# A change to a kernel

A Trainium2 kernel in Tile. Each change is traced through the code before it is run; then its result is given, and at the end why.

## The inputs

From the reference program:

~~~python
kernel_name = 'mk_decoder_preln_d2_seqx_r4_78df49'
~~~

The reference program's inputs, by name, type and shape:

~~~text
x: float32 [8, 256, 512]
ctx_2048: float32 [8, 256, 512]
mask_BxS2_ik0: int32 [8, 256]
L0_attn_w_qkv: float32 [1536, 512]
L0_attn_w_out: float32 [512, 512]
L0_attn_w_c1: float32 [128, 512]
L0_attn_w_c2: float32 [1, 128]
L0_xattn_Wq: float32 [512, 512]
L0_xattn_bq: float32 [512]
L0_xattn_Wk: float32 [512, 512]
L0_xattn_bk: float32 [512]
L0_xattn_Wv: float32 [512, 512]
L0_xattn_bv: float32 [512]
L0_xattn_Wo: float32 [512, 512]
L0_xattn_bo: float32 [512]
L0_xattn_ln_gamma: float32 [512]
L0_xattn_ln_beta: float32 [512]
L0_xattn_residual_scale: float32 []
L0_ffn_gate_weight: float32 [64, 512]
L0_ffn_Wg: float32 [64, 352, 512]
L0_ffn_Wu: float32 [64, 352, 512]
L0_ffn_Wd: float32 [64, 512, 352]
L0_ffn_Sg: float32 [704, 512]
L0_ffn_Su: float32 [704, 512]
L0_ffn_Sd: float32 [512, 704]
L1_attn_in_proj_w: float32 [1284, 512]
L1_attn_conv_w: float32 [768, 4]
L1_attn_conv_b: float32 [768]
L1_attn_dt_bias: float32 [4]
L1_attn_A_log: float32 [4]
L1_attn_D: float32 [4]
L1_attn_norm_w: float32 [512]
L1_attn_out_proj_w: float32 [512, 512]
L1_xattn_gamma: float32 []
L1_ffn_Wr: float32 [512, 8]
L1_ffn_br: float32 [8]
L1_ffn_W1: float32 [512, 2048]
L1_ffn_b1: float32 [2048]
L1_ffn_W2: float32 [2048, 512]
L1_ffn_b2: float32 [512]
L1_ffn_A1: float32 [8, 16, 512]
L1_ffn_B1: float32 [8, 2048, 16]
L1_ffn_A2: float32 [8, 16, 2048]
L1_ffn_B2: float32 [8, 512, 16]
~~~

## The kernel

This version passes the check below. Parts that the changes do not touch are left out, as marked.

~~~python
from contextlib import ExitStack
import numpy as np
import concourse.bass as bass
from concourse import mybir
F32 = mybir.dt.float32
I32 = mybir.dt.int32
U32 = mybir.dt.uint32
U8 = mybir.dt.uint8
BF16 = mybir.dt.bfloat16
AF = mybir.ActivationFunctionType
ALU = mybir.AluOpType
AX = mybir.AxisListType
PSUM = bass.MemoryType.PSUM
DRAM = bass.MemoryType.DRAM
P = 128
B, S, D = 8, 256, 512
T = B * S
NT = T // P
HC = D // P
LN_EPS = 1e-5
HD = 32
SCALE = HD**-0.5
NEG = -1e30
E0, M0, CAP, TOPK, NG, TG = 64, 352, 192, 6, 8, 3
MS, MB = 704, 118
EXPERT_BLOCKS = ((0, 128), (128, 112), (240, 112))
NSLOT = E0 * CAP
NSC = NSLOT // P
BAD = 16384
NH1, NST = 4, 128
E1, F1, R1 = 8, 2048, 16
LORA = 2.0
CONST_W = {
# ... lines 34 to 37 left out
NORM_W = {"sel": 56, "spread": HC * P}
COL_W = {"bq": 4, "bk": 4, "conv_b": 6, "conv_w": 24, "norm_w": 4, "b1": 16, "end": 1}
ROW_W = {
# ... lines 41 to 43 left out
SMALL_W = {"gate": HC * E0, "wr": HC * E1, "wdt": HC * NH1}
FFN_W = {"a1": HC * P, "b2l": D}
def offsets(widths):
    at, out = 0, {}
    for name, w in widths.items():
        out[name] = (at, at + w)
        at += w
    return out
class Decoder:
    def __init__(self, ctx, tc, a, out):
        self.tc, self.nc, self.a, self.out = tc, tc.nc, a, out
        self.cpool = ctx.enter_context(tc.tile_pool(name="const", bufs=1))
        self.xpool = ctx.enter_context(tc.tile_pool(name="x", bufs=1))
        self.wpool = ctx.enter_context(tc.tile_pool(name="w", bufs=8))
        self.dram = ctx.enter_context(tc.tile_pool(name="dram", bufs=1, space=DRAM))
    def pool(self, name, bufs=2):
        return self.tc.tile_pool(name=name, bufs=bufs, reuse_waits="tile")
    def psum(self, name):
        return self.tc.tile_pool(name=name, bufs=1, space=PSUM, reuse_waits="tile")
    def bank(self, tag):
        return self.ps.tile([P, 512], F32, tag=tag, name=tag, bufs=4 if tag == "sc" else 2)
    def weight(self, src, n, w, rows=P):
        t = self.wpool.tile([P, 2048], F32, tag="w", name="w")
        v = t[:rows, : n * w].rearrange("p (n w) -> p n w", n=n)
        self.nc.sync.dma_start(v, src)
        return v
    def pin(self, ins):
        return self.tc.keep_in_program_order(ins)
    def mm(self, out, lhs, rhs, start=True, stop=True):
        self.pin(self.nc.tensor.matmul(out, lhs, rhs, start=start, stop=stop))
    def load_constants(self):
        nc, a = self.nc, self.a
        c = self.cpool.tile([P, sum(CONST_W.values())], F32, name="c_const")
# ... lines 77 to 80 left out
        for i in range(NT):
            t = self.xpool.tile([P, D], F32, name=f"x{i}")
            nc.sync.dma_start(t, a["x"][i * P : (i + 1) * P, :])
            self.x.append(t)
        c = self.cpool.tile([P, sum(COL_W.values())], F32, name="c_cols")
        nc.sync.dma_start(c, a["cols"])
        self.col = {k: c[:, lo:hi] for k, (lo, hi) in offsets(COL_W).items()}
        c = self.cpool.tile([P, sum(ROW_W.values())], F32, name="c_rows")
        nc.sync.dma_start(c, a["rows"].partition_broadcast(P))
        self.row = {k: c[:, lo:hi] for k, (lo, hi) in offsets(ROW_W).items()}
        c = self.cpool.tile([P, sum(SMALL_W.values())], F32, name="c_small")
        nc.sync.dma_start(c, a["small"])
        self.small = {k: c[:, lo:hi] for k, (lo, hi) in offsets(SMALL_W).items()}
        self.nhalf = self.cpool.tile([P, 16], F32, name="c_nhalf")
        nc.vector.memset(self.nhalf, -0.5)
    def stage_constants(self, pool, name, widths):
        c = pool.tile([P, sum(widths.values())], F32, name=name)
        self.nc.sync.dma_start(c, self.a[name])
        return {k: c[:, lo:hi] for k, (lo, hi) in offsets(widths).items()}
    def rsqrt(self, pool, v, eps, tag):
        nc = self.nc
        n = v.shape[1]
        e = pool.tile([P, n], F32, tag=tag + "e", name=tag + "e")
        nc.vector.tensor_scalar(e, v, eps, None, ALU.add)
        r = pool.tile([P, n], F32, tag=tag + "r", name=tag + "r")
        nc.gpsimd.tensor_tensor(r, e, self.nhalf[:, :n], ALU.pow)
        return r
    def layernorm(self, pool, src, dst=None):
        nc = self.nc
        st = pool.tile([P, 6], F32, tag="ln_st", name="ln_st")
        nc.vector.bn_stats(st, src)
        mv = pool.tile([P, 2], F32, tag="ln_mv", name="ln_mv")
        nc.vector.bn_aggr(mv, st)
        r = self.rsqrt(pool, mv[:, 1:2], LN_EPS, "ln")
        if dst is None:
            dst = pool.tile([P, D], F32, tag="xn", name="xn", bufs=3)
        nc.vector.tensor_scalar(dst, src, mv[:, 0:1], r, ALU.subtract, ALU.mult)
        return dst
    def transpose(self, src, dst, n=HC):
        nc = self.nc
        t = self.bank("pt")
        for c in range(n):
            nc.tensor.transpose(t[:, c * P : (c + 1) * P], src[:, c * P : (c + 1) * P], self.ident)
        nc.any.tensor_copy(dst, t[:, : n * P].rearrange("p (c t) -> p c t", c=n))
    def project(self, out, lhs, rhs, n=HC):
        for c in range(n):
            self.nc.tensor.matmul(out, lhs(c), rhs(c), start=c == 0, stop=c == n - 1)
    def nan_clean(self, pool, src, tag, late=False, bufs=2):
        nc = self.nc
        shape = list(src.shape)
        fin = pool.tile(shape, U8, tag="fin", name="fin")
        nc.vector.tensor_scalar(fin, src, 0.0, 0.0, ALU.mult, ALU.is_equal)
        pos = pool.tile(shape, F32, tag="pos", name="pos", bufs=1)
        nc.gpsimd.tensor_scalar(pos, src, 0.0, 1e4, ALU.max, ALU.min)
        got = pool.tile(shape, F32, tag=tag, name=tag, bufs=bufs)
        nc.vector.tensor_scalar(got, src, 0.0, -1e4, ALU.min, ALU.max)
        (nc.gpsimd if late else nc.vector).tensor_tensor(got, got, pos, ALU.add)
        nc.vector.copy_predicated(got, fin, src)
        return got
    def diag(self, pool, r, n, tag="dg"):
        d = pool.tile([P, n, P], F32, tag=tag, name=tag, bufs=3)
        self.nc.gpsimd.tensor_tensor(
            d,
            self.ident.unsqueeze(1).to_broadcast([P, n, P]),
            r.unsqueeze(2).to_broadcast([P, n, P]),
            ALU.mult,
        )
        return d
    def l0_attention(self):
        nc, a = self.nc, self.a
        LEAD = 10
        W = 3 * P // 2
# ... lines 153 to 157 left out
        head = lambda j: slice(j * HD, (j + 1) * HD)
        half = lambda h: slice(h * S, (h + 1) * S)
        pairs = [i ^ 1 for i in range(32)]
        with ExitStack() as ctx:
# ... lines 162 to 164 left out
            bank = lambda: ps.tile([P, D], F32, tag="mm", name="mm", bufs=2)
            identb = one.tile([P, P], BF16, name="identb")
            nc.vector.tensor_copy(identb, self.ident)
            minus = one.tile([P, HC, P], BF16, name="minus")
# ... lines 169 to 174 left out
            def product(terms):
                for n, (out, lhs, rhs) in enumerate(terms):
                    self.mm(out, lhs, rhs, start=n == 0, stop=n == len(terms) - 1)
            def open_mm(out, lhs, rhs, start, stop):
                self.pin(nc.tensor.matmul(out, lhs, rhs, start=start, stop=stop, skip_group_check=True))
            def normal(b):
                made[b]["xn"] = [self.layernorm(pool, self.x[2 * b + i]) for i in range(2)]
            def turn(b):
                xnT = pool.tile([P, HC, S], F32, tag="xnT", name="xnT")
                for i, xn in enumerate(made[b]["xn"]):
                    t = bank()
                    for c in range(HC):
                        blk = slice(c * P, (c + 1) * P)
                        self.pin(nc.tensor.transpose(t[:, blk], xn[:, blk], self.ident))
                    nc.scalar.copy(xnT[:, :, i * P : (i + 1) * P], t.rearrange("p (c t) -> p c t", c=HC))
                made[b]["xnT"] = xnT
            def features(b, name, o):
# ... lines 192 to 201 left out
                got = pool.tile([P, D], F32, tag=f"{name}{o}", name=f"{name}{o}", bufs=3)
                nc.scalar.copy(got, t)
                turned = pool.tile([P, D], F32, tag="turned", name="turned")
# ... lines 205 to 209 left out
            def values(b, i):
                t = bank()
                product([(t, made[b]["xnT"][:, c, i * P : (i + 1) * P], wv[:, c, :]) for c in range(HC)])
                v = made[b][f"v{i}"] = pool.tile([P, D], F32, tag=f"v{i}", name=f"v{i}", bufs=3)
                nc.scalar.copy(v, t)
            def step(n):
# ... lines 216 to 218 left out
                if b1 < B:
                    g, h = divmod(s1, 2)
                    q, k, o = made[b1][f"q{g // 2}"], made[b1][f"k{g // 2}"], g % 2 * S
                    sc = ps.tile([P, 2, D], F32, tag="s", name="s")
# ... lines 223 to 225 left out
                if 0 <= n and b2 < B:
# ... lines 227 to 229 left out
                    st = ps.tile([P, 2, D], F32, tag="st", name="st")
# ... lines 231 to 236 left out
                if b1 < B:
                    if s1 == 0:
                        made[b1]["m"] = pool.tile([P, 2, 4, HC], F32, tag="m", name="m", bufs=6)
                    g, h = divmod(s1, 2)
                    for j in (2 * h, 2 * h + 1):
                        for i, (lo, hi) in enumerate(((0, P), (P, P + W))):
                            seen = pool.tile([P, W], F32, tag="seen", name="seen")
# ... lines 244 to 249 left out
                if 0 <= n and b2 < B:
# ... lines 251 to 256 left out
                    if h == 1:
                        made[b2][g] = pool.tile([P, 4, W + P], F32, tag="e", name="e", bufs=3)
# ... lines 259 to 261 left out
            def split(b):
                parts = pool.tile([P, 2, P], BF16, tag="parts", name="parts")
# ... lines 264 to 266 left out
                for n in range(3):
                    at = cols[:, :, :, n : n + 3 * HC : 3]
                    nc.vector.tensor_copy(at, m)
                    if n < 2:
                        rest = pool.tile([P, 2, 4, HC], F32, tag="m", name="m", bufs=6)
# ... lines 272 to 274 left out
            def turn_maxima(b):
                t = ps.tile([P, 2 * D], BF16, tag="mm", name="mt", bufs=2)
                for i in range(2):
                    self.pin(nc.tensor.transpose(t[:, i * P : (i + 1) * P], made[b]["parts"][:, i, :], identb))
                mT = made[b]["mT"] = pool.tile([P, S], BF16, tag="mT", name="mT")
                nc.scalar.copy(mT, t[:, :S])
            def outputs(b, g, which):
                w = made[b]
                e = w[g]
                if which == "acc":
                    if g % 2 == 0:
                        w["acc"] = ps.tile([P, D], F32, tag="acc", name="acc")
                    first, o, lhs = g % 2 == 0, g % 2 * S, lambda i, j: w[f"v{i}"][:, (4 * g + j) * HD : (4 * g + j + 1) * HD]
                else:
                    if g == 0:
                        w["sums"] = ps.tile([P, S], F32, tag="sums", name="sums")
# ... lines 291 to 297 left out
                if which == "acc" and g % 2 == 1:
                    w[f"o{g // 2}"] = o = pool.tile([P, D], F32, tag=f"o{g // 2}", name=f"o{g // 2}")
                    nc.scalar.copy(o, w["acc"])
                if which == "sums" and g == 3:
                    w["r"] = r = pool.tile([P, S], F32, tag="r", name="r")
                    nc.vector.reciprocal(r, w["sums"])
            def divide(b, o):
                w = made[b]
                t = bank()
                for h in range(2):
                    g = 2 * o + h
                    self.mm(t[:, half(h)], spread[:, g * P : (g + 1) * P], w["r"])
                nc.vector.tensor_tensor(w[f"o{o}"], w[f"o{o}"], t, ALU.mult)
            def result(b, i):
                w = made[b]
                t = bank()
                product([
                    (t, w[f"o{c // 2}"][:, c % 2 * S + i * P : c % 2 * S + (i + 1) * P], wo[:, c, :])
                    for c in range(HC)
                ])
                x = self.x[2 * b + i]
                nc.vector.tensor_tensor(x, x, t, ALU.add)
# ... lines 320 to 329 left out
            for n in range(-16, 8 * B + 18):
                if n >= -LEAD:
                    step(n)
                for lag, which in ((2, "acc"), (3, "sums")):
                    p = n - lag
                    if p >= 0 and p < 8 * B and p % 2 == 1:
                        outputs(p // 8, p % 8 // 2, which)
                for d, work in between[n % 8]:
                    if 0 <= n // 8 + d < B:
                        work(n // 8 + d)
    def l0_cross(self, front):
# ... lines 341 to 344 left out
        LO, HI = float(np.exp(np.float32(-50.0))), float(np.exp(np.float32(50.0)))
        head = lambda j: slice(j * HD, (j + 1) * HD)
        half = lambda h: slice(h * S, (h + 1) * S)
        with ExitStack() as ctx:
            one = ctx.enter_context(self.pool("b0c", 1))
            pool = ctx.enter_context(self.pool("b0"))
            ps = ctx.enter_context(self.psum("b0p"))
            bank = lambda: ps.tile([P, D], F32, tag="mm", name="mm", bufs=2)
            res = one.tile([P, 1], F32, name="res")
            nc.vector.tensor_scalar(res, self.row["res"], 0.0, 0.3, ALU.max, ALU.min)
            mi = one.tile([P, 2 * B], I32, name="mi")
            nc.sync.dma_start(mi, a["maskT"])
            upper = one.tile([P, 2 * B], F32, name="upper")
            nc.vector.tensor_copy(upper, mi)
            nc.vector.tensor_scalar(upper, upper, 0.5, HI, ALU.is_gt, ALU.mult)
            nc.vector.tensor_scalar(upper, upper, LO, None, ALU.max)
            at = self.stage_constants(one, "norm", NORM_W)
            sel, spread = at["sel"], at["spread"]
            made = {b: {} for b in range(B)}
            moe = front(one, pool, bank)
            def product(terms):
                for n, (out, lhs, rhs) in enumerate(terms):
                    self.mm(out, lhs, rhs, start=n == 0, stop=n == len(terms) - 1)
            def context(b):
                made[b]["ct"] = []
                for c in range(HC // 2):
                    t = pool.tile([P, 2 * S], F32, tag="raw", name="raw")
                    nc.sync.dma_start(
                        t.rearrange("p (c t) -> p c t", c=2),
                        a["ctxT"][2 * c * P : 2 * (c + 1) * P, half(b)].rearrange("(c p) t -> p c t", p=P),
                    )
                    made[b]["ct"].append(self.nan_clean(pool, t, f"ct{c}", True, 1))
            def normal(b):
                made[b]["xn"] = [pool.tile([P, D], F32, tag="xn", name="xn", bufs=3) for _ in range(2)]
                for i, xn in enumerate(made[b]["xn"]):
                    self.layernorm(pool, self.x[2 * b + i], xn)
            def turn(b):
                xnT = pool.tile([P, HC, S], F32, tag="xnT", name="xnT", bufs=1)
                for i, xn in enumerate(made[b]["xn"]):
                    t = bank()
                    for c in range(HC):
                        blk = slice(c * P, (c + 1) * P)
                        self.pin(nc.tensor.transpose(t[:, blk], xn[:, blk], self.ident))
                    nc.scalar.copy(xnT[:, :, i * P : (i + 1) * P], t.rearrange("p (c t) -> p c t", c=HC))
                made[b]["xnT"] = xnT
            def features(b, name, o):
                w, bias = (wq, "bq") if name == "q" else (wk, "bk")
                t = bank()
                raw = pool.tile([P, 2 * S], F32, tag="raw", name="raw")
                for h in range(2):
                    n = 2 * o + h
                    if name == "q":
                        src = [made[b]["xnT"][:, c, :] for c in range(HC)]
                    else:
                        src = [made[b]["ct"][c // 2][:, half(c % 2)] for c in range(HC)]
                    product([(t[:, half(h)], w[:, c, n * P : (n + 1) * P], src[c]) for c in range(HC)])
                for h in range(2):
                    n = 2 * o + h
                    nc.scalar.activation(
                        raw[:, half(h)], t[:, half(h)], AF.Identity, bias=self.col[bias][:, n : n + 1]
                    )
                made[b][f"{name}{o}"] = self.nan_clean(pool, raw, f"{name}{o}", True)
            def values(b, i):
                t = bank()
                ct = made[b]["ct"]
                product([
                    (t, ct[c // 2][:, c % 2 * S + i * P : c % 2 * S + (i + 1) * P], wv[:, c, :])
                    for c in range(HC)
                ])
                raw = pool.tile([P, D], F32, tag="raw", name="raw")
                nc.vector.tensor_tensor(raw, t, self.row["bv"], ALU.add)
                made[b][f"v{i}"] = self.nan_clean(pool, raw, f"v{i}", True)
            def scores(b, s):
                g, kc = divmod(s, 2)
                w, o = made[b], g % 2 * S
                q, k = w[f"q{g // 2}"], w[f"k{g // 2}"]
                if kc == 0:
                    w["st"] = ps.tile([P, 4, 2, S], F32, tag="st", name="st")
                st = w["st"]
                for j in range(4):
                    self.mm(st[:, j, kc, :], k[head(j), o + kc * P : o + (kc + 1) * P], q[head(j), o : o + S])
                e = pool.tile([P, 4, S], F32, tag="e", name="e", bufs=3)
                nc.scalar.activation(e, st[:, :, kc, :], AF.Exp, scale=SCALE)
                low = pool.tile([P, 4, S], F32, tag="low", name="low", bufs=1)
                nc.vector.tensor_scalar(low, e, 1.0, LO, ALU.min, ALU.max)
                nc.vector.scalar_tensor_tensor(e, e, 1.0, low, ALU.max, ALU.mult)
                nc.vector.tensor_scalar(e, e, upper[:, 2 * b + kc : 2 * b + kc + 1], None, ALU.min)
                w[s] = e
            def outputs(b, s):
                g, kc = divmod(s, 2)
                w = made[b]
                e = w.pop(s)
                if s % 4 == 0:
                    w["acc"] = ps.tile([P, D], F32, tag="acc", name="acc")
                if s == 0:
                    w["sums"] = ps.tile([P, S], F32, tag="sums", name="sums")
                for j in range(4):
                    h = slice((4 * g + j) * HD, (4 * g + j + 1) * HD)
                    self.mm(w["acc"][head(j), half(g % 2)], w[f"v{kc}"][:, h], e[:, j, :], kc == 0, kc == 1)
                for j in range(4):
                    self.mm(w["sums"][head(j), :], sel[:, 24 - 8 * g : 56 - 8 * g], e[:, j, :], s == 0, s == 7)
                if s % 4 == 3:
                    w[f"o{g // 2}"] = o = pool.tile([P, D], F32, tag=f"o{g // 2}", name=f"o{g // 2}", bufs=2 - g // 2)
                    nc.scalar.copy(o, w["acc"])
                if s == 7:
                    w["r"] = r = pool.tile([P, S], F32, tag="r", name="r", bufs=1)
                    nc.scalar.copy(r, w["sums"])
                    nc.vector.scalar_tensor_tensor(r, r, 1e-8, r, ALU.mult, ALU.add)
                    nc.vector.reciprocal(r, r)
            def divide(b, o):
                w = made[b]
                t = bank()
                for h in range(2):
                    g = 2 * o + h
                    self.mm(t[:, half(h)], spread[:, g * P : (g + 1) * P], w["r"])
                nc.vector.tensor_tensor(w[f"o{o}"], w[f"o{o}"], t, ALU.mult)
            def result(b, i):
# ... lines 462 to 467 left out
                raw = pool.tile([P, D], F32, tag="raw", name="raw")
                nc.vector.tensor_tensor(raw, t, self.row["bo"], ALU.add)
                d = self.nan_clean(pool, raw, "d")
                mu = pool.tile([P, 1], F32, tag="mu", name="mu")
# ... lines 472 to 474 left out
                var = pool.tile([P, 1], F32, tag="var", name="var")
# ... lines 476 to 518 left out
    def l0_moe(self, outer):
        nc, a = self.nc, self.a
        xn_d = self.dram.tile([T, D], F32, name="xn_d")
        y_d = self.dram.tile([NSLOT, D], F32, name="y_d")
        keep = outer.enter_context(self.pool("c0k", 1))
        topw = keep.tile([P, NT, 8], F32, name="topw")
        read = keep.tile([P, TOPK, NT], I32, name="read")
        slots = keep.tile([P, NSC], I32, name="slots")
# ... lines 527 to 530 left out
        def combine(pool, b):
            for i in (2 * b, 2 * b + 1):
                for k in range(TOPK):
                    y = pool.tile([P, D], F32, tag="ye", name="ye", bufs=6)
                    nc.gpsimd.indirect_dma_start(
                        y, None, y_d, bass.IndirectOffsetOnAxis(ap=read[:, k, i : i + 1], axis=0)
                    )
                    nc.vector.scalar_tensor_tensor(
                        self.x[i], y, topw[:, i, k : k + 1], self.x[i], ALU.mult, ALU.add
                    )
        return combine
    def l0_front(self, one, pool, bank, xn_d, topw, read, slots):
# ... lines 543 to 546 left out
        for n, name in (("g", "Sg"), ("u", "Su")):
            for c in range(2):
                t = self.wpool.tile([P, 2048], F32, tag="w", name="w")
# ... lines 550 to 555 left out
        for m in range(4, n_m):
            sd.append(one.tile([P, D], F32, name=f"sd{m}")[: rows(m), :])
            nc.sync.dma_start(sd[m], a["Sd"][m * MB : m * MB + rows(m), :])
        maps = [self.dram.tile([NSLOT, 1], I32, name=f"map{k}_d") for k in range(2)]
        by_lane = lambda m: m.rearrange("(p i) o -> p (i o)", p=P)
        zero = one.tile([P, NSC], I32, name="zero")
# ... lines 562 to 564 left out
        tok = one.tile([P, NT], I32, name="tok")
        nc.gpsimd.iota(tok, [[P, NT]], base=0, channel_multiplier=1)
        token = one.tile([P, NT], F32, name="token")
        nc.vector.tensor_copy(token, tok)
        nc.vector.tensor_scalar(token, token, 1.0, None, ALU.add)
        cum = one.tile([P, E0], F32, name="cum")
        nc.vector.memset(cum, 0.0)
        late = one.tile([P, E0], F32, name="late")
        nc.vector.memset(late, 0.0)
        work = {}
        def normal(b):
            work[b] = {"xn": [self.layernorm(pool, self.x[2 * b + i]) for i in range(2)]}
            for i, xn in enumerate(work[b]["xn"]):
                nc.sync.dma_start(xn_d[(2 * b + i) * P : (2 * b + i + 1) * P, :], xn)
        def turn(b):
            xnT = work[b]["xnT"] = pool.tile([P, HC, S], F32, tag="mT", name="mT", bufs=1)
            for i, xn in enumerate(work[b]["xn"]):
                t = bank()
                for c in range(HC):
                    blk = slice(c * P, (c + 1) * P)
                    self.pin(nc.tensor.transpose(t[:, blk], xn[:, blk], self.ident))
                nc.scalar.copy(xnT[:, :, i * P : (i + 1) * P], t.rearrange("p (c t) -> p c t", c=HC))
        def route(b):
            w = work[b]
            gate = self.small["gate"].rearrange("p (c e) -> p c e", c=HC)
            t = bank()
            lo = t[:, : 2 * E0].rearrange("p (i e) -> p i e", i=2)
            for i in range(2):
                for c in range(HC):
                    self.mm(lo[:, i, :], w["xnT"][:, c, i * P : (i + 1) * P], gate[:, c, :], c == 0, c == HC - 1)
            w["topi"] = topi = pool.tile([P, 2, 8], F32, tag="topi", name="topi")
            w["sel"] = self.l0_choose(pool, lo, topw[:, 2 * b : 2 * b + 2, :], topi)
        def slot(b):
            w = work[b]
            t = bank()
            pos = pool.tile([P, 2, E0], F32, tag="pos_e", name="pos_e", bufs=1)
# ... lines 601 to 608 left out
            past = pool.tile([P, 2, E0], F32, tag="past", name="past", bufs=1)
# ... lines 610 to 615 left out
            hit = pool.tile([P, 4, S], F32, tag="low", name="hit", bufs=1)
# ... lines 617 to 622 left out
            both = pool.tile([P, 2, TOPK], F32, tag="both", name="both")
            nc.vector.tensor_reduce(both, hit, AX.X, ALU.add)
            code = pool.tile([P, 2, TOPK], I32, tag="code", name="code")
# ... lines 626 to 636 left out
        def lanes(code, shape, tag, n=P):
            new = lambda name: pool.tile(shape, I32, tag=tag + name, name=tag + name)[:n]
            lane, col, write, far = (new(name) for name in ("lane", "col", "write", "far"))
            nc.vector.tensor_scalar(lane, code, P - 1, None, ALU.bitwise_and)
            nc.vector.tensor_scalar(col, code, 7, P - 1, ALU.logical_shift_right, ALU.bitwise_and)
            nc.vector.scalar_tensor_tensor(write, lane, float(NSC), col, ALU.mult, ALU.add)
            nc.vector.tensor_scalar(far, code, BAD, None, ALU.bitwise_and)
            nc.vector.tensor_tensor(write, write, far, ALU.add)
            return write
        def last():
# ... lines 647 to 649 left out
            who = pool.tile([P, 1], F32, tag="who", name="who")
            nc.vector.tensor_reduce(who[:E0], t[:E0, P : 2 * P], AX.X, ALU.max)
            nc.vector.tensor_scalar(who[:E0], who[:E0], -1.0, None, ALU.add)
            tok = pool.tile([P, 1], I32, tag="whoi", name="whoi")
            nc.vector.tensor_copy(tok[:E0], who[:E0])
            at = pool.tile([P, 1], F32, tag="at", name="at")
            nc.vector.tensor_scalar(at[:E0], t[:E0, :1], float(CAP), float(BAD), ALU.is_lt, ALU.mult)
            nc.vector.tensor_scalar(at[:E0], at[:E0], self.col["end"][:E0], None, ALU.add)
            code = pool.tile([P, 1], I32, tag="whoc", name="whoc")
# ... lines 659 to 664 left out
            parts = [pool.tile([P, NSC], I32, tag=f"part{k}", name=f"part{k}", bufs=1) for k in range(2)]
# ... lines 666 to 668 left out
        def hidden(b, m):
            w = work[b]
            if m == 0:
                w["hT"] = pool.tile([P, n_m, S], F32, tag="hT", name="hT", bufs=1)
# ... lines 673 to 680 left out
            act = pool.tile([P, S], F32, tag="act", name="act")
            nc.scalar.activation(act[:n], t[:n, :S], AF.Silu)
            nc.vector.tensor_tensor(w["hT"][:n, m, :], act[:n], t[:n, S:], ALU.mult)
        def down(b, i):
            t = bank()
            for m in range(n_m):
                self.mm(t, work[b]["hT"][: rows(m), m, i * P : (i + 1) * P], sd[m], m == 0, m == n_m - 1)
            x = self.x[2 * b + i]
            nc.vector.tensor_tensor(x, x, t, ALU.add)
# ... lines 690 to 693 left out
    def softmax(self, pool, logits, n, tag):
        nc = self.nc
        m = pool.tile([P, 1], F32, tag=tag + "m", name=tag + "m")
        nc.vector.tensor_reduce(m, logits, AX.X, ALU.max, negate=True)
        e = pool.tile([P, n], F32, tag=tag + "x", name=tag + "x")
        s = pool.tile([P, 1], F32, tag=tag + "s", name=tag + "s")
        nc.scalar.activation(e, logits, AF.Exp, bias=m, accum_out=s)
        r = pool.tile([P, 1], F32, tag=tag + "r", name=tag + "r")
        nc.vector.reciprocal(r, s)
        nc.vector.tensor_scalar(e, e, r, None, ALU.mult)
        return e
    def l0_choose(self, pool, logits, topw, topi):
# ... lines 706 to 708 left out
        new = lambda tag, w, dt=F32: pool.tile([P, 2, w], dt, tag=tag, name=tag, bufs=1)
# ... lines 710 to 741 left out
        sel = new("sel", E0)
# ... lines 743 to 746 left out
    def l0_experts(self, pool, xn_d, slots, y_d):
        nc, a = self.nc, self.a
        state = {}
        def gather(pair, n):
            w = state.setdefault(pair, {})
            if n == 0:
                w["xgT"] = pool.tile([P, HC, 2 * CAP], F32, tag="xgT", name="xgT")
            xg = pool.tile([P, D], F32, tag="xg", name="xg", bufs=6)
            i = 3 * pair + n
            nc.gpsimd.indirect_dma_start(
                xg, None, xn_d, bass.IndirectOffsetOnAxis(ap=slots[:, i : i + 1], axis=0)
            )
            w[n] = xg
        def turn(pair, n):
            w = state[pair]
            t = self.bank("pt")
            for c in range(HC):
                blk = slice(c * P, (c + 1) * P)
                self.pin(nc.tensor.transpose(t[:, blk], w[n][:, blk], self.ident))
            nc.any.tensor_copy(w["xgT"][:, :, n * P : (n + 1) * P], t.rearrange("p (c t) -> p c t", c=HC))
        def load(pair, h):
            e = 2 * pair + h
            w = state[pair]
            w["g", h] = self.weight(a["Wg"][e].rearrange("p (c m) -> p c m", c=HC), HC, M0)
            w["u", h] = self.weight(a["Wu"][e].rearrange("p (c m) -> p c m", c=HC), HC, M0)
            t = self.wpool.tile([P, 2048], F32, tag="w", name="w")
            wd = w["d", h] = t[:, : 3 * D].rearrange("p (n w) -> p n w", n=3)
            nc.sync.dma_start(wd[:, 0, :], a["Wd"][e, :P, :])
            nc.sync.dma_start(wd[:112, 1:, :], a["Wd"][e, P:, :].rearrange("(c p) o -> p c o", p=112))
            w["a", h] = pool.tile([P, 3, CAP], F32, tag="aT", name="aT", bufs=4)
        def hidden(pair, h, m):
# ... lines 778 to 786 left out
            act = pool.tile([P, CAP], F32, tag="act", name="act", bufs=3)
            nc.scalar.activation(act[:n_m], ps[:n_m, :CAP], AF.Silu)
            nc.vector.tensor_tensor(w["a", h][:n_m, m, :], act[:n_m], ps[:n_m, S : S + CAP], ALU.mult)
        def first(pair, h):
            w = state[pair]
            ps = self.bank("mm")
            for m, (_, n_m) in enumerate(EXPERT_BLOCKS):
                self.mm(ps, w["a", h][:n_m, m, :P], w["d", h][:n_m, m, :], m == 0, m == 2)
            e = 2 * pair + h
            y = pool.tile([P, D], F32, tag="yo", name="yo", bufs=4)
            nc.any.tensor_copy(y, ps)
            nc.sync.dma_start(y_d[e * CAP : e * CAP + P, :], y)
        def last(pair):
# ... lines 800 to 807 left out
            y = pool.tile([P, D], F32, tag="yo", name="yo", bufs=4)
# ... lines 809 to 816 left out
        late = []
# ... lines 818 to 835 left out
    def l1_mamba(self, combine):
# ... lines 837 to 846 left out
        with ExitStack() as ctx:
# ... lines 848 to 850 left out
            bank = lambda tag: ps.tile([P, D], F32, tag=tag, name=tag, bufs=4 if tag == "sc" else 2)
            ea = one.tile([P, NH1], F32, name="ea")
            nc.scalar.activation(ea, self.row["A_log"], AF.Exp)
            made = {b: {} for b in range(B)}
            def product(terms):
                for n, (out, lhs, rhs) in enumerate(terms):
                    self.mm(out, lhs, rhs, start=n == 0, stop=n == len(terms) - 1)
            def normal(b):
                made[b]["xn"] = [self.layernorm(pool, self.x[2 * b + i]) for i in range(2)]
            def turn(b):
                xnT = made[b]["xnT"] = pool.tile([P, HC, S], F32, tag="xnT", name="xnT")
                for i, xn in enumerate(made[b]["xn"]):
                    t = bank("pt")
                    for c in range(HC):
                        blk = slice(c * P, (c + 1) * P)
                        self.pin(nc.tensor.transpose(t[:, blk], xn[:, blk], self.ident))
                    nc.scalar.copy(xnT[:, :, i * P : (i + 1) * P], t.rearrange("p (c t) -> p c t", c=HC))
            def convolve(b, o):
                w = made[b]
                if o == 0:
                    w["xbc"] = pool.tile([P, 6, S], F32, tag="xbc", name="xbc")
                    w["cin"] = pool.tile([P, 6, S + 3], F32, tag="cin", name="cin")
# ... lines 873 to 882 left out
                for h in range(2):
                    n = 2 * o + h
                    tap = lambda k: self.col["conv_w"][:, 4 * n + k : 4 * n + k + 1]
                    acc = pool.tile([P, S], F32, tag="acc", name="acc", bufs=3)
# ... lines 887 to 892 left out
            def gate(b, i):
                w = made[b]
                t = bank("mm")
                product([(t, w["xnT"][:, c, i * P : (i + 1) * P], wz[:, c, :]) for c in range(HC)])
                z = w["z", i] = pool.tile([P, D], F32, tag=f"z{i}", name=f"z{i}")
                nc.scalar.activation(z, t, AF.Silu)
            def steps(b):
# ... lines 900 to 907 left out
                w["dA"] = pool.tile([P, 2, NH1], F32, tag="dA", name="dA")
# ... lines 909 to 911 left out
            def begin(b, i):
                w = made[b]
                tok = slice(i * P, (i + 1) * P)
                xb = pool.tile([P, 2, P], F32, tag="xb", name="xb")
# ... lines 916 to 920 left out
                tri = pool.tile(wide, F32, tag="tri", name="tri", bufs=1)
# ... lines 922 to 926 left out
                mT = pool.tile(wide, F32, tag="mT", name="mT")
                nc.vector.tensor_tensor(mT, heads(gram), each(self.le), ALU.mult)
                L = pool.tile(wide, F32, tag="L", name="L", bufs=1)
                nc.scalar.activation(L, heads(seg), AF.Exp)
                xdt = pool.tile(wide, F32, tag="xdt", name="xdt")
                nc.gpsimd.tensor_tensor(xdt, each(xb[:, 0, :]), across(w["dt"][:, i, :]), ALU.mult)
                nc.gpsimd.tensor_tensor(mT, mT, L, ALU.mult)
                y = pool.tile(wide, F32, tag="y", name="y")
                nc.gpsimd.tensor_tensor(y, each(xb[:, 0, :]), across(self.row["D"]), ALU.mult)
                pc = bank("pt")
                self.mm(pc[:, :NH1], self.le if i else self.gt, dA)
                dec = pool.tile([P, NH1], F32, tag="dec", name="dec")
                nc.scalar.activation(dec, pc[:, :NH1], AF.Exp)
                if i == 0:
                    left = pool.tile(wide, F32, tag="left", name="left", bufs=1)
# ... lines 942 to 944 left out
            def scan(b, i):
# ... lines 946 to 948 left out
                if i == 0:
                    pst = bank("sc")
                    self.mm(pst, w["bs"], w["left"].rearrange("p h n -> p (h n)"))
                    w["state"] = pool.tile(wide, F32, tag="state", name="state", bufs=1)
# ... lines 953 to 957 left out
                if i == 1:
# ... lines 959 to 961 left out
                    off = pool.tile(wide, F32, tag="off", name="off", bufs=1)
# ... lines 963 to 965 left out
                ms = pool.tile([P, NH1], F32, tag="ms", name="ms")
                sq = pool.tile([P, P], F32, tag="sq", name="sq")
# ... lines 968 to 971 left out
            def scale(b, i):
                y = made[b]["chunk", i][2]
                nc.vector.tensor_tensor(y, y, across(made[b]["gn", i]), ALU.mult)
            def flip(b, i):
                w = made[b]
                y = w["chunk", i][2]
                t = bank("pt")
                for h in range(NH1):
                    self.pin(nc.tensor.transpose(t[:, h * P : (h + 1) * P], y[:, h, :], self.ident))
                yT = w["yT", i] = pool.tile(wide, F32, tag="yT", name="yT")
                nc.vector.tensor_tensor(yT, heads(t), across(self.col["norm_w"]), ALU.mult)
            def result(b, i):
                yT = made[b]["yT", i]
                t = bank("mm")
                product([(t, yT[:, c, :], wo[:, c, :]) for c in range(HC)])
                x = self.x[2 * b + i]
                nc.vector.tensor_tensor(x, x, t, ALU.add)
# ... lines 989 to 998 left out
    def softplus(self, pool, ps):
        nc = self.nc
        t = lambda tag: pool.tile([P, 2, NH1], F32, tag=tag, name=tag)
# ... lines 1002 to 1017 left out
    def l1_cross(self):
        nc, a = self.nc, self.a
        LEAD = 12
        with ExitStack() as ctx:
# ... lines 1022 to 1024 left out
            identb = one.tile([P, P], BF16, name="identb")
            nc.vector.tensor_copy(identb, self.ident)
            minus = one.tile([P, P], BF16, name="minus")
# ... lines 1028 to 1032 left out
            def begin(u):
                b, i = divmod(u, 2)
                if i == 0:
                    vTs[b] = pool.tile([P, HC, S], F32, tag="vT", name="vT", bufs=3)
# ... lines 1037 to 1039 left out
                k = pool.tile([P, D], F32, tag="k", name="k", bufs=4)
                nc.sync.dma_start(k, a["ctx"][b * S + i * P : b * S + (i + 1) * P, :])
                q = pool.tile([P, D], F32, tag="q", name="q", bufs=4)
                self.layernorm(pool, self.x[2 * b + i], q)
                m = pool.tile([P, HC, 4], F32, tag="m", name="m", bufs=6)
                unit[u] = dict(q=q, k=k, m=m, e={})
            def first(g):
                w, c, h = unit[g // 8], g % 8 // 2, g % 2
                got = []
                for j in (2 * h, 2 * h + 1):
                    sc = ps.tile([P, D], F32, tag="s", name="s", bufs=3)
                    self.mm(sc, w["q"][head(j), c * P : (c + 1) * P], w["k"][head(j), :])
                    got.append((w["m"][:, c, j : j + 1], sc))
                return got
            def split(u):
                parts = pool.tile([P, HC, P], BF16, tag="parts", name="parts")
                nc.gpsimd.memset(parts, 0.0)
                cols = parts.rearrange("p c (j s) -> p c j s", j=4)
                m = unit[u]["m"]
                for n in range(3):
                    nc.vector.tensor_copy(cols[:, :, :, n], m)
                    if n < 2:
                        rest = pool.tile([P, HC, 4], F32, tag="m", name="m", bufs=6)
                        nc.vector.tensor_tensor(rest, m, cols[:, :, :, n], ALU.subtract)
                        m = rest
                unit[u]["parts"] = parts
            def turn(u):
                t = ps.tile([P, 2 * D], BF16, tag="s", name="mt", bufs=3)
                for c in range(HC):
                    self.pin(nc.tensor.transpose(t[:, c * P : (c + 1) * P], unit[u]["parts"][:, c, :], identb))
                mT = pool.tile([P, D], BF16, tag="mT", name="mT")
                nc.scalar.copy(mT, t[:, :D])
                unit[u]["mT"] = mT
            def second(t):
                w, kc, h = unit[t // 8], t % 8 // 2, 1 - t % 2
                if h == 1:
                    w["e"][kc] = pool.tile([P, 4, D], F32, tag="e", name="e", bufs=3)
                got = []
                for j in (2 * h, 2 * h + 1):
                    st = ps.tile([P, D], F32, tag="st", name="st", bufs=3)
# ... lines 1080 to 1085 left out
            def outputs(u, kc, which):
                w = unit[u]
                b, i = divmod(u, 2)
                if kc == 0:
                    w[which] = ps.tile([P, D if which == "acc" else P], F32, tag=which, name=which)
# ... lines 1091 to 1102 left out
            def end(u):
                w = unit.pop(u)
                acc = pool.tile([P, D], F32, tag="o", name="o")
                nc.scalar.activation(acc, w["acc"], AF.Copy, scale=self.row["gamma"])
                r = pool.tile([P, P], F32, tag="r", name="r")
                nc.vector.reciprocal(r, w["sums"])
                ending[u] = acc, r
            def quotient(u):
                acc, r = ending.pop(u)
                t = ps.tile([P, D], F32, tag="s", name="rb", bufs=3)
                for c in range(HC):
                    blk = slice(c * P, (c + 1) * P)
                    self.mm(t[:, blk], spread[:, blk], r)
                rb = pool.tile([P, D], F32, tag="rb", name="rb")
                nc.scalar.copy(rb, t)
                nc.gpsimd.tensor_tensor(acc, acc, rb, ALU.mult)
                nc.gpsimd.tensor_tensor(self.x[u], self.x[u], acc, ALU.add)
# ... lines 1120 to 1144 left out
    def l1_ffn(self):
        nc, a = self.nc, self.a
        NF = F1 // P
        G = 2 * P
# ... lines 1149 to 1153 left out
        with ExitStack() as ctx:
            one = ctx.enter_context(self.pool("f0c", 1))
            pool = ctx.enter_context(self.pool("f0"))
            b1 = one.tile([P, F1], F32, name="b1l")
            nc.sync.dma_start(b1, a["B1"])
            a2 = one.tile([P, NF, P], F32, name="a2l")
# ... lines 1160 to 1162 left out
            b2 = one.tile([P, D], F32, name="b2")
            nc.sync.dma_start(b2, a["b2"].partition_broadcast(P))
            for g in range(T // G):
                xnT = pool.tile([P, HC, G], F32, tag="xnT", name="xnT")
                hot = [pool.tile([P, G], F32, tag=f"hot{k}", name=f"hot{k}") for k in range(2)]
                wts = [pool.tile([P, G], F32, tag=f"wts{k}", name=f"wts{k}") for k in range(2)]
                wsum = pool.tile([P, 2], F32, tag="wsum", name="wsum")
# ... lines 1170 to 1177 left out
                for k in range(2):
                    t = pool.tile([P, G], F32, tag=f"t1{k}", name=f"t1{k}")
                    nc.vector.scalar_tensor_tensor(t, ps[:, :G], LORA, hot[k], ALU.mult, ALU.mult)
                    t1.append(t)
                mix = pool.tile([P, NF, G], F32, tag="mix", name="mix", bufs=1)
                pt2 = [self.bank("pt") for _ in range(2)]
                for f in range(NF):
# ... lines 1185 to 1187 left out
                    base = pool.tile([P, G], F32, tag="base", name="base")
                    nc.any.tensor_copy(base, ps[:, :G])
                    got = []
                    for k in range(2):
                        ps = self.bank("sc")
                        nc.tensor.matmul(ps[:, :G], b1[:, cols], t1[k], start=True, stop=True)
                        h = pool.tile([P, G], F32, tag=f"h{k}", name=f"h{k}")
# ... lines 1195 to 1201 left out
                for k in range(2):
                    t = pool.tile([P, G], F32, tag=f"t2{k}", name=f"t2{k}", bufs=1)
# ... lines 1204 to 1218 left out
    def l1_route(self, pool, xnT, hot, wts, wsum, tok):
        nc = self.nc
        wr = self.small["wr"].rearrange("p (c e) -> p c e", c=HC)
        ps = self.bank("mm")
        self.project(ps[:, :E1], lambda c: xnT[:, c, :], lambda c: wr[:, c, :])
        lg = pool.tile([P, E1], F32, tag="lg", name="lg")
        nc.vector.tensor_tensor(lg, ps[:, :E1], self.row["br"], ALU.add)
        probs = self.softmax(pool, lg, E1, "r1")
        top = pool.tile([P, 8], F32, tag="top", name="top")
        nc.vector.max(top, probs)
        ti = pool.tile([P, 8], U32, tag="ti", name="ti")
        nc.vector.max_index(ti, top, probs)
        tf = pool.tile([P, 8], F32, tag="tf", name="tf")
        nc.vector.tensor_copy(tf, ti)
        nc.vector.tensor_tensor(wsum, top[:, 0:1], top[:, 1:2], ALU.add)
        for k in range(2):
            oh = pool.tile([P, E1, R1], F32, tag="oh", name="oh")
# ... lines 1236 to 1246 left out
def decode(tc, a, out):
    with ExitStack() as ctx:
        d = Decoder(ctx, tc, a, out)
        d.load_constants()
        with ExitStack() as late:
            d.l0_attention()
            combine = d.l0_moe(late)
            d.l1_mamba(combine)
        d.l1_cross()
        with d.psum("ps2") as d.ps:
            d.l1_ffn()
def shape_constants():
# ... lines 1259 to 1268 left out
    parts = {
# ... lines 1270 to 1273 left out
        "cos": np.cos(ang), "sin": np.where(p % 2 == 0, -1.0, 1.0) * np.sin(ang),
        "sel": row((np.arange(56) // 8) == 3),
        "spread": np.concatenate([p == f // HD * HD + 8 * g for g in range(HC)], axis=1),
    }
    join = lambda names: np.concatenate([np.asarray(parts[k], np.float32) for k in names], axis=1)
    return {"const": join(CONST_W), "const0": join(STAGE0_W), "norm": join(NORM_W)}
def layouts(i):
    c = np.ascontiguousarray
    along = lambda v, w=1: v.reshape(-1, P, w).transpose(1, 0, 2).reshape(P, -1)
    feats = lambda w: w.reshape(HC, P, -1).transpose(1, 0, 2).reshape(P, -1)
    flat = lambda v: np.reshape(v, (1, -1))
    ctx = i["ctx_2048"].reshape(T, D)
    proj = i["L1_attn_in_proj_w"].T
    cols = {
        "bq": along(i["L0_xattn_bq"]), "bk": along(i["L0_xattn_bk"]),
        "conv_b": along(i["L1_attn_conv_b"]), "conv_w": along(i["L1_attn_conv_w"], 4),
        "norm_w": along(i["L1_attn_norm_w"]), "b1": along(i["L1_ffn_b1"]),
        "end": np.arange(1, P + 1, dtype=np.float32)[:, None] * CAP - 1,
    }
    rows = {
# ... lines 1294 to 1304 left out
    return {
        "x": c(i["x"].reshape(T, D)), "ctx": c(ctx), "ctxT": c(ctx.T), "maskT": c(i["mask_BxS2_ik0"].reshape(2 * B, P).T),
        **shape_constants(),
        "cols": np.concatenate([cols[k] for k in COL_W], axis=1),
        "rows": np.concatenate([flat(rows[k]) for k in ROW_W], axis=1),
        "small": np.concatenate([small[k] for k in SMALL_W], axis=1),
        "ffn": np.concatenate([ffn[k] for k in FFN_W], axis=1), "b2": flat(i["L1_ffn_b2"]),
# ... lines 1312 to 1321 left out
def kernel(**inputs):
# ... lines 1323 to 1328 left out
    for name, v in given.items():
        arrays[f"in_{name}"] = v
        aps[name] = nc.dram_tensor(f"in_{name}", v.shape, mybir.dt.from_np(v.dtype), kind="ExternalInput").ap()
    out = nc.dram_tensor("out", (T, D), F32, kind="ExternalOutput").ap()
# ... lines 1333 to 1337 left out
~~~

## The check

Each version is built for the chip and then run in the instruction-level simulator with its race detector on. The run must end, and the outputs must be finite and agree with the reference within bounds. A version can fail by a data race, a semaphore race, a deadlock, NaN or inf, wrong values, a read of memory that it has not written, or a refusal by the build. The simulator fills memory that was never written with NaN and refuses most reads of bytes that still belong to an earlier tile. Tile gives a tile its slot at its first write; tiles of one tag take their slots in the order in which the code first writes them, while other ready work may be reordered; a deadlock over slots is found when the kernel is built.

## Change 1, to the kernel above

~~~diff
--- before.py
+++ after.py
@@ -125,16 +125,14 @@
     def project(self, out, lhs, rhs, n=HC):
         for c in range(n):
             self.nc.tensor.matmul(out, lhs(c), rhs(c), start=c == 0, stop=c == n - 1)
-    def nan_clean(self, pool, src, tag, late=False, bufs=2):
+    def nan_clean(self, pool, src, tag, bufs=2):
         nc = self.nc
         shape = list(src.shape)
         fin = pool.tile(shape, U8, tag="fin", name="fin")
         nc.vector.tensor_scalar(fin, src, 0.0, 0.0, ALU.mult, ALU.is_equal)
-        pos = pool.tile(shape, F32, tag="pos", name="pos", bufs=1)
-        nc.gpsimd.tensor_scalar(pos, src, 0.0, 1e4, ALU.max, ALU.min)
         got = pool.tile(shape, F32, tag=tag, name=tag, bufs=bufs)
-        nc.vector.tensor_scalar(got, src, 0.0, -1e4, ALU.min, ALU.max)
-        (nc.gpsimd if late else nc.vector).tensor_tensor(got, got, pos, ALU.add)
+        nc.vector.tensor_scalar(got, src, 1e4, -1e4, ALU.min, ALU.max)
+        nc.vector.scalar_tensor_tensor(got, src, 0.0, got, ALU.max, ALU.min)
         nc.vector.copy_predicated(got, fin, src)
         return got
     def diag(self, pool, r, n, tag="dg"):
@@ -349,7 +347,7 @@
             one = ctx.enter_context(self.pool("b0c", 1))
             pool = ctx.enter_context(self.pool("b0"))
             ps = ctx.enter_context(self.psum("b0p"))
-            bank = lambda: ps.tile([P, D], F32, tag="mm", name="mm", bufs=2)
+            bank = lambda: ps.tile([P, D], F32, tag="mm", name="mm", bufs=3)
             res = one.tile([P, 1], F32, name="res")
             nc.vector.tensor_scalar(res, self.row["res"], 0.0, 0.3, ALU.max, ALU.min)
             mi = one.tile([P, 2 * B], I32, name="mi")
@@ -373,7 +371,7 @@
                         t.rearrange("p (c t) -> p c t", c=2),
                         a["ctxT"][2 * c * P : 2 * (c + 1) * P, half(b)].rearrange("(c p) t -> p c t", p=P),
                     )
-                    made[b]["ct"].append(self.nan_clean(pool, t, f"ct{c}", True, 1))
+                    made[b]["ct"].append(self.nan_clean(pool, t, f"ct{c}", 1))
             def normal(b):
                 made[b]["xn"] = [pool.tile([P, D], F32, tag="xn", name="xn", bufs=3) for _ in range(2)]
                 for i, xn in enumerate(made[b]["xn"]):
@@ -403,7 +401,7 @@
                     nc.scalar.activation(
                         raw[:, half(h)], t[:, half(h)], AF.Identity, bias=self.col[bias][:, n : n + 1]
                     )
-                made[b][f"{name}{o}"] = self.nan_clean(pool, raw, f"{name}{o}", True)
+                made[b][f"{name}{o}"] = self.nan_clean(pool, raw, f"{name}{o}")
             def values(b, i):
                 t = bank()
                 ct = made[b]["ct"]
@@ -413,7 +411,7 @@
                 ])
                 raw = pool.tile([P, D], F32, tag="raw", name="raw")
                 nc.vector.tensor_tensor(raw, t, self.row["bv"], ALU.add)
-                made[b][f"v{i}"] = self.nan_clean(pool, raw, f"v{i}", True)
+                made[b][f"v{i}"] = self.nan_clean(pool, raw, f"v{i}")
             def scores(b, s):
                 g, kc = divmod(s, 2)
                 w, o = made[b], g % 2 * S
@@ -434,21 +432,29 @@
                 g, kc = divmod(s, 2)
                 w = made[b]
                 e = w.pop(s)
-                if s % 4 == 0:
+                if kc == 0:
                     w["acc"] = ps.tile([P, D], F32, tag="acc", name="acc")
-                if s == 0:
-                    w["sums"] = ps.tile([P, S], F32, tag="sums", name="sums")
-                for j in range(4):
-                    h = slice((4 * g + j) * HD, (4 * g + j + 1) * HD)
-                    self.mm(w["acc"][head(j), half(g % 2)], w[f"v{kc}"][:, h], e[:, j, :], kc == 0, kc == 1)
-                for j in range(4):
-                    self.mm(w["sums"][head(j), :], sel[:, 24 - 8 * g : 56 - 8 * g], e[:, j, :], s == 0, s == 7)
-                if s % 4 == 3:
-                    w[f"o{g // 2}"] = o = pool.tile([P, D], F32, tag=f"o{g // 2}", name=f"o{g // 2}", bufs=2 - g // 2)
-                    nc.scalar.copy(o, w["acc"])
+                acc = w["acc"]
+                for n, lhs in enumerate((
+                    lambda j: w[f"v{kc}"][:, (4 * g + j) * HD : (4 * g + j + 1) * HD],
+                    lambda j: sel[:, 24 - 8 * g : 56 - 8 * g],
+                )):
+                    for j in range(4):
+                        self.pin(nc.tensor.matmul(
+                            acc[head(j), half(n)], lhs(j), e[:, j, :], start=kc == 0 and n == 0, stop=kc == 1,
+                            skip_group_check=True,
+                        ))
+                if kc == 1:
+                    if g % 2 == 0:
+                        w[f"o{g // 2}"] = pool.tile([P, D], F32, tag=f"o{g // 2}", name=f"o{g // 2}", bufs=2 - g // 2)
+                    nc.scalar.copy(w[f"o{g // 2}"][:, half(g % 2)], acc[:, :S])
+                    if g == 0:
+                        w["r"] = pool.tile([P, S], F32, tag="r", name="r")
+                        nc.scalar.copy(w["r"], acc[:, S:])
+                    else:
+                        nc.vector.tensor_tensor(w["r"], w["r"], acc[:, S:], ALU.add)
                 if s == 7:
-                    w["r"] = r = pool.tile([P, S], F32, tag="r", name="r", bufs=1)
-                    nc.scalar.copy(r, w["sums"])
+                    r = w["r"]
                     nc.vector.scalar_tensor_tensor(r, r, 1e-8, r, ALU.mult, ALU.add)
                     nc.vector.reciprocal(r, r)
             def divide(b, o):
~~~

### Trace

1. The hunks, in order.
   - `nan_clean`: drops `late`, the `pos` tile (tag `pos`, one 2 KiB slot) and two instructions (a GpSimd clamp and an add). It adds a two-sided clamp and a `scalar_tensor_tensor`, both on VectorE.
   - `bank` in `l0_cross`: PSUM tag `mm` goes from 2 to 3 slots.
   - `context`, `features`, `values`: call signatures.
   - `outputs`: tag `sums` goes. `acc` is now made once per g, with values in columns 0:256 and sums in 256:512. Matmul flags change. `o0`/`o1` are written by halves, and `r` is accumulated in SBUF with the default 2 slots.

2. `nan_clean` values. The clamp is `nc.vector.tensor_scalar(got, src, 1e4, -1e4, ALU.min, ALU.max)`, followed by `nc.vector.scalar_tensor_tensor(got, src, 0.0, got, ALU.max, ALU.min)`. The operand order follows the kernel's own `scalar_tensor_tensor(write, lane, float(NSC), col, ALU.mult, ALU.add)`, that is (in0 op0 scalar) op1 in1.
   - +inf: the first gives 1e4, the second min(inf, 1e4) = 1e4.
   - -inf: the first gives -1e4, the second min(max(-inf, 0) = 0, -1e4) = -1e4.
   - A finite value such as -3: min(0, -3) = -3. For 5: min(5, 5) = 5. `copy_predicated(got, fin, src)` restores finite values in any case.
   - NaN: the old code gave 0 only if max(NaN, 0) returned 0. With that rule the new first line gives a finite bound and the second min(0, 1e4) = 0. If the rule were to propagate, both forms would give NaN.
   The values agree.

3. Does the in-place `got` break? Output and in1 are the same elements at the same positions, with no shift, and there are two SBUF inputs, so no mode splits one tensor over two ports. Both start at partition 0, so the different-quadrant hazard is absent. The read after write between the two VectorE lines is on one tracked tile, so a wait is generated. `src` is `raw`, or the `t` of tag `raw`, both in SBUF. This closes.

4. Call sites. `f"ct{c}", 1` now binds 1 to `bufs`, as intended: before it was `True, 1`. `features` and `values` drop `True`. `self.nan_clean(pool, raw, "d")` in `result` already used defaults. No printed call still passes a stale argument.

5. PSUM space. Before: `mm` 2 banks, `st` [P,4,2,256] fp32 = 8 KiB = 4 banks, `acc` 1, `sums` padded to 1; total 8. After: 3 + 4 + 1 = 8. It fits exactly. SBUF: `r` gains 1 KiB and `pos` gives up 2 KiB, so the sum falls.

6. Accumulation flags, first trip s=0 (g=0, kc=0). With n=0, j=0..3 each issue `start=True` into `acc[head(j), 0:256]`. `head(j)` is partitions 32j..32j+31, one quadrant. With n=1, `start=False` goes into `acc[head(j), 256:512]`.
   Question: does n=1 add onto stale contents? The Trainium skill's PSUM page states that `first_mm` clears the bits of the whole 2 KiB bank on the quadrants written. So the start in quadrant j clears columns 256:512 of that quadrant too, and n=1 finds clear bits and overwrites.
   Question: does a start for j=1 wipe j=0? Its quadrant differs, so no.
   At s=1 (kc=1) neither n starts, and both add onto set bits. The matmuls are pinned, so all n=0 precede n=1. The same holds at s=2, 4 and 6 with a new tile. This closes.

7. The group check: `skip_group_check=True` is passed in the same form as `open_mm`. The argument exists. K is 128, so there is one row tile. Only column tiles differ, and the skill's PSUM page allows different column tiles into one bank.

8. Sums. `sel` has ones in columns 24..31 of 56. For g=0, slice 24:56 puts ones at local 0..7; g=1, 16:48, local 8..15; g=3, 0:32, local 24..31. Each g therefore fills rows 32j+8g..+7 and gives zeros elsewhere. `e` is capped by `upper`, so 0·e is 0.
   g=0 copies `acc[:, S:]` to `r`; g=1, 2, 3 add. After s=7, `r` equals the old `sums`. Then `r = w["r"]`, the 1e-8 scaling and the reciprocal are unchanged. `spread` reads the rows as before.

9. `o` halves. g=0 makes `o0` and writes columns 0:256; g=1 writes 256:512 of the same tile. g=2 makes `o1` and g=3 finishes it. `divide` and `result` read whole tiles, which are filled after g=1 and g=3. No unwritten read appears, provided `divide` follows s=7; it must, since `w["r"]` was complete only there before as well. `w["acc"]` is replaced only at kc=0, and `acc` is taken afresh each call.

10. Bank collision. For g>=1, ScalarE reads `acc[:, :S]` and VectorE reads `acc[:, S:]`, the same bank and the same quadrants. The skill's PSUM page says that even two reads collide. Both accesses are on one tile, and the framework's bank-level tracking serializes same-bank pairs of two engines within a tensor. `tensor_tensor` has only one PSUM input, which is legal. This closes.

11. Slots. `acc` has one slot, now taken at s=0, 2, 4, 6. The matmul at s=2 waits for the copy of `o0` and the write of `r` at s=1.
   - `r` is first written at s=1 instead of s=7. With 2 slots, r(b) waits for the readers of r(b-2), the `divide(b-2)` matmuls. They must precede s=2 of b on the pinned PE queue, more than one whole item after s=7 of b-2.
   - `o1` has one slot (`bufs=2 - g // 2`) and is first written at s=5 instead of s=7. So the matmul at s=6 of b needs `result(b-1, *)` earlier on PE. Previously the acc demand came only at s=0 of b+1.
   - `o0` has two slots, and its write moves from s=3 to s=1. `result(b-2)` must precede s=2 of b.
   The placement loop is left out (partly left out: lines 476 to 518), so whether `result(b-1, 1)` is issued before s=6 cannot be read. The printed facts give no cycle. A depth of six steps after s=7 leaves room for two `divide` and two `result` calls.

12. `bank` with three slots only loosens waits. `fin` and `raw` keep two slots, and every reader of each is issued within `nan_clean`. GpSimd loses work, and no wait is lost that is not regenerated from tile accesses.

13. Weighing. No value, space, legality or ordering fault follows from the printed lines. The riskiest new access is the n=1 matmul with `start=False` on a fresh bank, closed by the start per quadrant at n=0 in pinned order. The remaining doubt is the earlier write of the single-slot `o1` against the unseen placement of `result`, which would be a deadlock found at build. The forecast is a pass.

Verdict before the run: it passes the check (chance of passing: 77 in 100).

### Result

The version passed the check. It also gave the right result on a Trainium2 chip.

## Why change 1 passed

A near version produced NaN or inf:

~~~text
NonfiniteError: in_cols has 128 nonfinite elements, 1.6666666666666667%
~~~

From that version to this one:

~~~diff
--- before.py
+++ after.py
@@ -37,5 +37,5 @@
 STAGE0_W = {"mask": 320, "keep": 320, "cos": S, "sin": S}
 NORM_W = {"sel": 56, "spread": HC * P}
-COL_W = {"bq": 4, "bk": 4, "conv_b": 6, "conv_w": 24, "norm_w": 4, "b1": 16, "end": 1, "low": 1}
+COL_W = {"bq": 4, "bk": 4, "conv_b": 6, "conv_w": 24, "norm_w": 4, "b1": 16, "end": 1}
 ROW_W = {
     "bv": D, "bo": D, "ln_g": D, "ln_b": D, "br": E1,
@@ -132,6 +132,6 @@
         nc.vector.tensor_scalar(fin, src, 0.0, 0.0, ALU.mult, ALU.is_equal)
         got = pool.tile(shape, F32, tag=tag, name=tag, bufs=bufs)
-        nc.vector.tensor_scalar(got, src, -1e4, 1e4, ALU.max, ALU.min)
-        nc.vector.scalar_tensor_tensor(got, src, self.col["low"], got, ALU.is_ge, ALU.mult)
+        nc.vector.tensor_scalar(got, src, 1e4, -1e4, ALU.min, ALU.max)
+        nc.vector.scalar_tensor_tensor(got, src, 0.0, got, ALU.max, ALU.min)
         nc.vector.copy_predicated(got, fin, src)
         return got
@@ -1296,5 +1296,4 @@
         "norm_w": along(i["L1_attn_norm_w"]), "b1": along(i["L1_ffn_b1"]),
         "end": np.arange(1, P + 1, dtype=np.float32)[:, None] * CAP - 1,
-        "low": np.full((P, 1), -np.inf, np.float32),
     }
     rows = {
~~~

The easiest place to break is the rewritten cleaner, which must map NaN to 0 and ±inf to ±1e4 without the removed `pos` tile. `tensor_scalar(got, src, 1e4, -1e4, ALU.min, ALU.max)` bounds every element. Then `scalar_tensor_tensor(got, src, 0.0, got, ALU.max, ALU.min)` takes max(src, 0) and the minimum with that bound. If max and min return the non-NaN operand, as the removed `0.0, 1e4, ALU.max, ALU.min` line also needed, NaN gives 1e4 first and 0 second. Finite elements are restored by `copy_predicated`.

The near version dropped NaN by comparing `src` with `self.col["low"]`, a column filled by `np.full((P, 1), -np.inf, np.float32)`. Its message names `in_cols`, an input, not a computed tile. The widths 4+4+6+24+4+16+1+1 give 60 columns, 7680 elements, and the 128 infinities are 1.6667 %. So the rule, from the message, is that a kernel input that the kernel loads as float32 may not hold nonfinite values. The immediate `0.0` needs no such column. That run shows nothing about the near version's arithmetic.

The other risk, sums sharing a bank with values, is held by `start=kc == 0 and n == 0`: by the PSUM page, that start clears the bits of the whole bank on each quadrant written.

The trace in hindsight. The forecast was right. Step 2 decided the cleaner and step 6 the shared bank. Step 1 miscounts: the diff drops three instructions of `nan_clean`, the VectorE clamp `tensor_scalar(got, src, 0.0, -1e4, ALU.min, ALU.max)` among them, and adds two. Nothing later in the trace rests on that count.

Two steps rested on unseen lines. Step 11 took "A depth of six steps after s=7 leaves room" from a count of s=0 to s=5, without the placement of `divide` and `result`, which is left out. Step 12 said of `fin` and `raw` that "every reader of each is issued within `nan_clean`"; the printed callers show that, but part of `result` is left out.

The pass settles that no slot deadlock arises over single-slot `o1` or earlier `r`. Step 2 left the NaN rule of max and min conditional.

To carry over. When a NaN or inf cleaner is rewritten, follow NaN, +inf, -inf and a finite value through both operations, and check that any constant it needs reaches the kernel as a finite input or an immediate.
